# A change to a kernel

A Trainium2 kernel in raw Bass. Each change is traced through the code before it is run; then its result is given, and at the end why.

## The kernel

This version passes the check below. Parts that the changes do not touch are left out, as marked.

~~~python
import math
from contextlib import ExitStack
import concourse.bass as bass
from concourse import mybir
F32 = mybir.dt.float32
F32R = mybir.dt.float32r
I32 = mybir.dt.int32
U32 = mybir.dt.uint32
ALU = mybir.AluOpType
ACT = mybir.ActivationFunctionType
AX = mybir.AxisListType
P = 128
B, S, D = 4, 512, 512
T = B * S
NT = T // P
TB = S // P
KC = D // P
HEADS, HN = 16, 32
QUADS = 4
E = 8
# ... lines 21 to 29 left out
SA, CA, GA, SB_, CB, GB = range(6)
# ... lines 31 to 39 left out
SHARED_FIRST = B - 1
EARLY = 2
class Core:
    def __init__(self, nc, stack, ins, out):
        self.nc, self.stack, self.ins, self.out, self.sems = nc, stack, ins, out, {}
        self.x = None
        self.ident = self.sb("ident", [P, P])
        self.passed = self.sem("waits_passed")
        self.eps = self.sb("eps", [P, 1])
        self.early_scale, self.early_bias = (self.sb(f"early_{n}", [P, EARLY * TB]) for n in ("scale", "bias"))
# ... lines 50 to 54 left out
        self.dispatch1 = nc.dram_tensor("dispatch1", (E * T + SPARE * P, D), F32, kind="Internal").ap()
        self.qk_parts = nc.dram_tensor("qk_parts", (QUADS, B, 4, P, S), F32, kind="Internal").ap()
        self.v_rows = nc.dram_tensor("v_rows", (B, P, TB, D), F32, kind="Internal").ap()
    def sb(self, name, shape, dtype=F32, stack=None):
        return (stack or self.stack).enter_context(self.nc.sbuf_tensor(name, shape, dtype))
    def ps(self, name, shape, stack):
        return stack.enter_context(self.nc.psum_tensor(name, shape, F32))
    def sem(self, name):
        if name not in self.sems:
            self.sems[name] = self.nc.alloc_semaphore(name)
        return self.sems[name]
    def retire(self, *prefixes):
        names = [n for n in self.sems if n.startswith(prefixes)]
        self.nc.clear_and_free_semaphores([self.sems.pop(n) for n in names])
# ... lines 69 to 73 left out
class Modulation:
# ... lines 75 to 82 left out
        self.rows = k.sb("mod_rows_sb", [P, self.BANKS, D], stack=st)
# ... lines 84 to 90 left out
    def place(self, buf, row):
# ... lines 92 to 96 left out
        return sum(len(group) for group in self.groups[:g + 1])
    def load_c(self, eng):
        eng.dma_start(self.c_t[:, :, :, :], self.k.ins["c_t"]).then_inc(self.c_loaded, 16)
    def load_w(self, eng, g):
        for row in self.groups[g]:
# ... lines 102 to 104 left out
            eng.dma_start(self.w[:, self.slot(row), :],
                          self.k.ins["wmod"][6 * row[0] + row[1]]).then_inc(self.w_loaded[g], 16)
# ... lines 107 to 119 left out
    def finish(self, dve, g):
        dve.wait_ge(self.multiplied, g + 1)
        for row in self.groups[g]:
            n = row[1]
            src, dst, sign = self.place(self.psum, row), self.place(self.rows, row), self.place(self.sign, row)
            if n in (CA, CB):
                dve.tensor_scalar(dst, src, 1.0, None, ALU.add).then_inc(self.rows_done, 1)
            elif n in (SA, SB_):
                dve.tensor_copy(dst, src).then_inc(self.rows_done, 1)
            else:
                dve.tensor_scalar(sign, src, 0.0, 2.0, ALU.is_ge, ALU.mult).then_inc(self.half_step, 1)
                dve.wait_ge(self.half_step, self.halves + 1)
                dve.tensor_scalar(sign, sign, -1.0, None, ALU.add).then_inc(self.half_step, 1)
# ... lines 133 to 140 left out
    def store(self, eng, g):
        for row in self.groups[g]:
            eng.wait_ge(self.rows_done, self.order.index(row) + 1)
            eng.dma_start(self.k.mod_rows[row[0], row[1]], self.place(self.rows, row)).then_inc(self.stored[g], 16)
Q_LO, K_HI, Q_HI, K_LO = range(4)
def project_qkv(k):
    nc, ins = k.nc, k.ins
# ... lines 148 to 168 left out
    with ExitStack() as st:
# ... lines 170 to 176 left out
        sd, rstd, shift = (k.sb(f"ln1_{s}", [P, NT], stack=st) for s in ("sd", "rstd", "shift"))
# ... lines 178 to 195 left out
        with nc.Block() as block:
            @block.sync
            def _(sp):
# ... lines 199 to 206 left out
                sp.dma_start(wraw[:, 0:2], ins["wqk"]).then_inc(wqk_loaded, 16)
                sp.dma_start(wraw[:, 2], ins["wv"]).then_inc(wv_loaded, 16)
# ... lines 209 to 235 left out
            def _(act):
                def center(b):
# ... lines 238 to 241 left out
                    for i in range(TB):
                        t = b * TB + i
                        act.activation(x[:, b % 2, i, :], x[:, b % 2, i, :], ACT.Identity, scale=rstd[:, t:t + 1],
                                       bias=shift[:, t:t + 1]).then_inc(centered, 1)
                def take_h(b, c):
# ... lines 247 to 251 left out
                    scale, bias = cols[:, CA, c, b:b + 1], cols[:, SA, c, b:b + 1]
# ... lines 253 to 287 left out
            def _(pool):
                pool.memset(k.ident[:, :], 0.0).then_inc(cleared, 1)
# ... lines 290 to 349 left out
            def _(dve):
                def statistics(b):
                    dve.wait_ge(x_loaded[b % 2], 16 * (b // 2 + 1))
                    tiles = slice(b * TB, (b + 1) * TB)
                    for i in range(TB):
                        dve.bn_stats(stats[:, b * TB + i, :], x[:, b % 2, i, :]).then_inc(stats_done, 1)
                    for i in range(TB):
                        t = b * TB + i
                        dve.wait_ge(stats_done, t + 1)
                        dve.bn_aggr(mean_var[:, t, :], stats[:, t, :]).then_inc(var_done, 1)
                    dve.wait_ge(sd_done, b + 1)
                    dve.reciprocal(rstd[:, tiles], sd[:, tiles]).then_inc(rstd_done, 1)
                    dve.wait_ge(rstd_done, b + 1)
                    dve.scalar_tensor_tensor(out=shift[:, tiles], in0=mean_var[:, tiles, 0], scalar=-1.0,
                                             in1=rstd[:, tiles], op0=ALU.mult, op1=ALU.mult).then_inc(shift_done, 1)
# ... lines 365 to 402 left out
def attention0(k, ctx_t, wproj):
    nc, ins = k.nc, k.ins
# ... lines 405 to 416 left out
    with ExitStack() as st:
# ... lines 418 to 433 left out
        with nc.Block() as block:
            @block.sync
            def _(sp):
# ... lines 437 to 459 left out
                for b in range(B):
                    sp.dma_start(k.x[:, b * TB:(b + 1) * TB, :],
                                 ins["x"][b * S:(b + 1) * S, :].rearrange("(t p) d -> p t d", p=P)).then_inc(x_loaded, 16)
# ... lines 463 to 468 left out
                sp.dma_start(wproj[:, :, :], ins["wproj"]).then_inc(w_loaded, 16)
# ... lines 470 to 472 left out
            def _(pool):
# ... lines 474 to 479 left out
                for g in range(GROUPS):
                    for p in range(2):
                        for a in range(4):
# ... lines 483 to 485 left out
                            pool.tensor_tensor(sums[:, p, a, :], prob[:, 2 * p, a, :], prob[:, 2 * p + 1, a, :],
                                               ALU.add).then_inc(summed, 1)
# ... lines 488 to 493 left out
            def _(pe):
# ... lines 495 to 506 left out
                def turn_max(g):
                    pe.wait_ge(max_done, 8 * g + 8)
                    pe.transpose(max_t[0:16, 0:P], mx[:, :], k.ident[:, :]).then_inc(max_full, 1)
# ... lines 510 to 585 left out
            def _(act):
                def negate(g):
# ... lines 588 to 590 left out
                    act.activation(neg[:, :], max_t[0:16, 0:P], ACT.Copy, scale=-1.0).then_inc(max_negated, 1)
# ... lines 592 to 599 left out
                def weights(g, s):
# ... lines 601 to 605 left out
                    act.activation(prob[:, t, a, :], scT[:, n % 2, :], ACT.Exp, scale=NORM).then_inc(p_ready, 1)
# ... lines 607 to 646 left out
class Room:
    def __init__(self, flat_ap):
        self.flat, self.used = flat_ap, 0
    def fits(self, *shape):
        return self.used + math.prod(shape) <= self.flat.shape[1]
    def take(self, *shape):
        first, self.used = self.used, self.used + math.prod(shape)
        names = " ".join("abc"[:len(shape)])
        return self.flat[:, first:self.used].rearrange(f"p ({names}) -> p {names}", **dict(zip("abc", shape)))
class NormPass:
    def __init__(self, k, st, name, *which, sems, before=0, early=0, place=None, copies=1):
        self.k, self.which, self.before, self.early, self.copies = k, which, before, early, copies
        place = place or (lambda n, *shape: k.sb(f"{name}_{n}", [P, *shape], stack=st))
        self.gate_loaded, self.mod_loaded = k.sem(f"{sems}_gate_loaded"), k.sem(f"{sems}_mod_loaded")
        self.mod = place("mod", 3, D)
        self.delta = place("delta", TB, D)
        self.delta_ready, self.gated, self.added = (k.sem(f"{sems}_{s}") for s in ("delta_ready", "gated", "added"))
# ... lines 664 to 669 left out
        self.stats_done, self.var_done, self.sd_done, self.rstd_done, self.centered, self.scaled, self.h_ready = (
            k.sem(f"{sems}_{s}") for s in ("stats_done", "var_done", "sd_done", "rstd_done", "centered", "scaled", "h_ready"))
    def count(self, b, tiles=0):
        return TB * (self.before + b) + tiles
    def h_tile(self, b, i):
        return self.h[:, b % self.copies * TB + i, :]
    def count_x(self, b, tiles=0):
        return self.count(b - self.early, tiles)
    def load_gate(self, eng, b):
        eng.wait_ge(self.gated, self.count_x(b))
        eng.dma_start(self.mod[:, 0, :], self.k.mod_tile(*self.which[0], b)).then_inc(self.gate_loaded, 16)
    def load_mod(self, eng, b):
        eng.wait_ge(self.h_ready, self.count(b))
        for n in (1, 2):
            eng.dma_start(self.mod[:, n, :], self.k.mod_tile(*self.which[n], b)).then_inc(self.mod_loaded, 16)
    def wait_gate(self, eng, b):
        eng.wait_ge(self.gate_loaded, 16 * (self.before + b - self.early + 1))
    def wait_mod(self, eng, b):
        eng.wait_ge(self.mod_loaded, 32 * (self.before + b + 1))
    def gate(self, pool, b):
        self.wait_gate(pool, b)
        for i in range(TB):
            pool.wait_ge(self.delta_ready, self.count_x(b, i + 1))
            pool.tensor_tensor(self.delta[:, i, :], self.delta[:, i, :], self.mod[:, 0, :],
                               ALU.mult).then_inc(self.gated, 1)
    def add(self, dve, b):
        for i in range(TB):
            x = tile_of(self.k.x, b * TB + i)
            dve.wait_ge(self.gated, self.count_x(b, i + 1))
            dve.tensor_tensor(x, x, self.delta[:, i, :], ALU.add).then_inc(self.added, 1)
    def statistics(self, dve, b):
        wait_alone(dve, self.added, self.count_x(b, TB), self.k.passed)
        for i in range(TB):
            dve.bn_stats(self.stats[:, i, :], tile_of(self.k.x, b * TB + i)).then_inc(self.stats_done, 1)
        wait_alone(dve, self.stats_done, self.count_x(b, TB), self.k.passed)
        for i in range(TB):
            dve.bn_aggr(self.mean_var[:, i, :], self.stats[:, i, :]).then_inc(self.var_done, 1)
    def root(self, act, b):
        act.wait_ge(self.var_done, self.count_x(b, TB))
        act.activation(self.sd[:, :], self.mean_var[:, :, 1], ACT.Sqrt, bias=self.k.eps[:, 0:1]).then_inc(self.sd_done, 1)
    def columns(self, dve, b):
        dve.wait_ge(self.sd_done, self.before + b - self.early + 1)
        dve.wait_ge(self.centered, self.count(b))
        dve.reciprocal(self.rstd[:, :], self.sd[:, :]).then_inc(self.rstd_done, 1)
        dve.wait_ge(self.rstd_done, self.before + b - self.early + 1)
        dve.scalar_tensor_tensor(out=self.bias[:, :], in0=self.mean_var[:, :, 0], scalar=-1.0, in1=self.rstd[:, :],
                                 op0=ALU.mult, op1=ALU.mult).then_inc(self.bias_done, 1)
    def center_by_columns(self, act, b):
        if b >= self.early:
            act.wait_ge(self.bias_done, b - self.early + 1)
        for i in range(TB):
            t = b * TB + i
            scale, bias = ((self.k.early_scale[:, t:t + 1], self.k.early_bias[:, t:t + 1]) if b < self.early else
                           (self.rstd[:, i:i + 1], self.bias[:, i:i + 1]))
            act.activation(self.h_tile(b, i), tile_of(self.k.x, t), ACT.Identity, scale=scale, bias=bias
                           ).then_inc(self.centered, 1)
    def scale(self, pool, b):
        self.wait_mod(pool, b)
        for i in range(TB):
            pool.wait_ge(self.centered, self.count(b, i + 1))
            pool.tensor_tensor(self.h_tile(b, i), self.h_tile(b, i), self.mod[:, 1, :], ALU.mult).then_inc(self.scaled, 1)
    def shift(self, dve, b):
        self.wait_mod(dve, b)
        for i in range(TB):
            dve.wait_ge(self.scaled, self.count(b, i + 1))
            dve.tensor_tensor(self.h_tile(b, i), self.h_tile(b, i), self.mod[:, 2, :], ALU.add).then_inc(self.h_ready, 1)
class RouterPass:
    def __init__(self, k, st, name, w_name, norm, logits, before=0, banks=None, place=None):
        self.k, self.norm, self.logits, self.w_name, self.before = k, norm, logits, w_name, before
        self.w_loaded = k.sem(f"{name}_w_loaded")
        place = place or (lambda n, *shape: k.sb(f"{name}_{n}", [P, *shape], stack=st))
# ... lines 741 to 748 left out
    def load(self, eng):
        eng.dma_start(self.w[:, :, :], self.k.ins[self.w_name]).then_inc(self.w_loaded, 16)
    def tensor(self, pe, b):
# ... lines 752 to 758 left out
        for i in range(TB):
# ... lines 760 to 764 left out
            if i == 0:
                pe.wait_ge(self.logits_taken, self.before + b)
# ... lines 767 to 807 left out
def project_and_experts0(k, ctx_t, wproj, logits, routing):
    nc, ins = k.nc, k.ins
# ... lines 810 to 822 left out
    early_gates, early_shared_loaded = sem("early_gates"), [sem(f"early_shared_loaded{b}") for b in range(EARLY)]
    early_gathered = [sem(f"early_gathered{i}") for i in range(TB)]
    early_first, early_second, early_sum, early_gated, early_added = (
        sem(f"early_{n}") for n in ("first", "second", "sum", "gated", "added"))
# ... lines 827 to 838 left out
    with ExitStack() as st:
        def sb(n, shape, dtype=F32):
            return k.sb(f"e0_{n}", shape, dtype, stack=st)
# ... lines 842 to 862 left out
        norm = NormPass(k, st, "n0", (0, GA), (0, CB), (0, SB_), sems="norm_a")
        router = RouterPass(k, st, "r0", "gate_w", norm, logits, banks=(
# ... lines 865 to 879 left out
        place = total
        pos, row, keep = (sb(f"route_{n}", [P, 2, NT]) for n in ("pos", "row", "keep"))
        base, counts = sb("route_base", [P, 2, E]), sb("route_counts", [P, 2, E])
        FIRST, LAST = SHARED_FIRST, B + E - 1
# ... lines 884 to 907 left out
        def by_filling(eng, v, tiles):
# ... lines 909 to 912 left out
            def choose(steps):
                with eng.If(filled > 4 * P):
                    steps(5)
                with eng.Else():
                    steps(4)
# ... lines 918 to 922 left out
        with nc.Block() as block:
            @block.sync
            def _(sp):
                def load_x(v, tiles):
                    sp.dma_start(x_raw[:, 0:tiles, :], region((k.h_rows0, k.dispatch), v, tiles)).then_inc(x_loaded, 16)
                def load_branch(w):
                    sp.dma_start(wub_raw[:, :], of_expert(ins["wu_b2"], w)).then_inc(branch_loaded, 16)
                def load_weights(w, g):
                    for raw, name in ((w1_raw, "w1"), (w2_raw, "w2")):
                        sp.dma_start(raw[:, g % 2, :, :].rearrange("p c n -> p (c n)"),
                                     of_expert(ins[name][:, g], w)).then_inc(w_loaded[g % 2], 16)
# ... lines 934 to 961 left out
                def clear_rows(v):
                    sp.wait_ge(zeros_ready, 1)
                    rows = k.dispatch1[0:E * T, :].rearrange("(r p n) d -> r p n d", r=E, p=P)[bass.ds(v - FIRST, 1)]
# ... lines 965 to 967 left out
                def load_early():
                    sp.wait_ge(router.logits_taken, B)
                    sp.wait_ge(xt_full, KC * (LAST + 1))
                    sp.wait_ge(y_stored, 16 * EARLY)
                    for b in range(EARLY):
                        sp.dma_start(norm.mod[:, b, :], k.mod_tile(0, GB, b)).then_inc(early_gates, 16)
# ... lines 974 to 978 left out
                sp.dma_start(bias[:, :], ins["bproj"].broadcast_to([P, D])).then_inc(proj_loaded, 16)
# ... lines 980 to 982 left out
                sp.dma_start(wd_raw[:, :, :], ins["wd"]).then_inc(small_loaded, 16)
                sp.dma_start(b1[:, :], ins["b1"]).then_inc(small_loaded, 16)
# ... lines 985 to 1005 left out
            def _(pool):
                def gather(t):
                    if t == 0:
                        pool.wait_ge(y_stored, 16 * LAST)
                    if t >= TB:
                        pool.wait_ge(early_second, t - TB + 1)
                    for c in range(2):
                        pool.indirect_dma_start(
                            out=early_rows[c][t % TB], out_offset=None, in_=k.expert_out,
                            in_offset=bass.IndirectOffsetOnAxis(ap=routing.gather_row[:, c, t:t + 1], axis=0),
                        ).then_inc(early_gathered[t % TB], 16)
                def gate(t):
                    if t == 0:
                        pool.wait_ge(early_gates, 16 * EARLY)
                    pool.wait_ge(early_sum, t + 1)
                    delta = norm.delta[:, t % TB, :]
                    pool.tensor_tensor(delta, delta, norm.mod[:, t // TB, :], ALU.mult).then_inc(early_gated, 1)
# ... lines 1023 to 1057 left out
            def _(pe):
                def turn(v, tiles, c, first=False):
                    before = splits(v)
                    if c == 0:
                        pe.wait_ge(x_loaded, 16 * v + 16)
                        if first:
                            pe.wait_ge(router.t_taken, TB)
# ... lines 1065 to 1067 left out
                    else:
                        pe.wait_ge(xt_split, before + c - 1)
# ... lines 1070 to 1078 left out
                def body(v, w, tiles, after):
# ... lines 1080 to 1155 left out
                    choose = by_filling(pe, v, tiles)
# ... lines 1157 to 1166 left out
                def count():
                    pe.wait_ge(tables, 5)
                    pe.wait_ge(onehot_done, 2)
                    pe.wait_ge(router.logits_taken, B)
# ... lines 1171 to 1188 left out
            def _(act):
                def take_x(v, tiles):
                    for c in order(tiles):
                        if c is None:
                            act.wait_ge(xt5_full, v - (FIRST - 1))
# ... lines 1194 to 1197 left out
                def first_product(t):
# ... lines 1199 to 1201 left out
                    act.activation(norm.delta[:, t % TB, :], early_rows[0][t % TB], ACT.Copy,
                                   scale=routing.weight[:, 0, t:t + 1]).then_inc(early_first, 1)
                def center(b):
                    act.wait_ge(router.t_full, router.count(b))
                    act.wait_ge(stored, 16 * TB * b)
                    norm.center_by_columns(act, b)
                def body(v, w, tiles, after):
                    def take(a, dst, width, bias, used):
                        parts = halves(used)
                        for i, (n, rows) in enumerate(parts):
                            wait_alone(act, h_full, 2 * (STEPS * v + a + 1) + i + 1 - len(parts), k.passed)
                            act.activation(dst[:, rows], hb[0:width, i, 0:n], ACT.Gelu,
                                           bias=bias).then_inc(gelu_done, 2 // len(parts))
# ... lines 1215 to 1224 left out
                    def steps(used):
# ... lines 1226 to 1239 left out
                        if isinstance(v, int) and v == LAST:
# ... lines 1241 to 1244 left out
                            act.wait_ge(early_var, EARLY * TB)
# ... lines 1246 to 1251 left out
                    choose = by_filling(act, v, tiles)
# ... lines 1253 to 1261 left out
                    for t in range(tiles):
                        last = act.copy(y_sb[:, t, :], y[:, t, :])
                    last.then_inc(y_taken, 1)
# ... lines 1265 to 1278 left out
            def _(dve):
# ... lines 1280 to 1294 left out
                def split_x(v, tiles):
                    for c in order(tiles):
                        if c is None:
                            dve.wait_ge(xt5_hi, v - (FIRST - 1))
# ... lines 1299 to 1341 left out
                def step(ins):
                    routing.steps += 1
                    ins.then_inc(step_done, 1)
# ... lines 1345 to 1352 left out
                def chances():
                    dve.wait_ge(iota_done, 2)
                    dve.wait_ge(router.logits_taken, B)
# ... lines 1356 to 1358 left out
                def choices():
# ... lines 1360 to 1364 left out
                    for t in range(NT):
                        last = dve.max(best[:, t, :], logits[:, t, :])
# ... lines 1367 to 1370 left out
                    for t in range(NT):
                        last = dve.max_index(index[:, t, :], best[:, t, :], logits[:, t, :])
# ... lines 1373 to 1381 left out
                def rows():
# ... lines 1383 to 1421 left out
                def early_sums(t):
                    delta = norm.delta[:, t % TB, :]
                    dve.wait_ge(early_first, t + 1)
                    dve.scalar_tensor_tensor(out=delta, in0=early_rows[1][t % TB], scalar=routing.weight[:, 1, t:t + 1],
                                             in1=delta, op0=ALU.mult, op1=ALU.add).then_inc(early_second, 1)
                    dve.wait_ge(early_shared_loaded[t // TB], 16)
                    dve.wait_ge(early_second, t + 1)
                    dve.scalar_tensor_tensor(out=delta, in0=early_shared[t // TB][:, t % TB, :], scalar=0.2, in1=delta,
                                             op0=ALU.mult, op1=ALU.add).then_inc(early_sum, 1)
                def early_residual(t):
                    dve.wait_ge(early_gated, t + 1)
                    dve.tensor_tensor(k.x[:, t, :], k.x[:, t, :], norm.delta[:, t % TB, :], ALU.add).then_inc(early_added, 1)
# ... lines 1434 to 1482 left out
class Combine:
    def __init__(self, k, place, routing, source, norm, shared):
        self.k, self.routing, self.source, self.norm, self.shared = k, routing, source, norm, shared
        self.rows = place("rows", 2, TB, D)
# ... lines 1487 to 1490 left out
    def load_shared(self, eng, b):
        eng.wait_ge(self.norm.delta_ready, self.norm.count_x(b))
        eng.dma_start(self.shared_rows[:, :, :],
                      self.shared[bass.ds(b, 1), 0:S, :].rearrange("a (t p) d -> p (a t) d", p=P)
                      ).then_inc(self.shared_loaded, 16)
    def gather(self, pool, b):
        pool.wait_ge(self.norm.delta_ready, self.norm.count_x(b))
        for c in range(2):
            for i in range(TB):
                pool.indirect_dma_start(
                    out=self.rows[:, c, i, :], out_offset=None, in_=self.source,
                    in_offset=bass.IndirectOffsetOnAxis(ap=self.routing.gather_row[:, c, b * TB + i:b * TB + i + 1], axis=0),
                ).then_inc(self.gathered[c], 16)
    def weight(self, c, b, i):
        return self.routing.weight[:, c, bass.ds(b * TB + i, 1)]
    def first_products(self, act, b):
        act.wait_ge(self.norm.added, self.norm.count_x(b))
        act.wait_ge(self.gathered[0], 16 * TB * (b - self.norm.early + 1))
        for i in range(TB):
            act.activation(self.norm.delta[:, i, :], self.rows[:, 0, i, :], ACT.Copy,
                           scale=self.weight(0, b, i)).then_inc(self.first, 1)
    def sum(self, dve, b):
        delta = self.norm.delta
        dve.wait_ge(self.gathered[1], 16 * TB * (b - self.norm.early + 1))
        for i in range(TB):
            dve.wait_ge(self.first, TB * (b - self.norm.early) + i + 1)
            dve.scalar_tensor_tensor(out=delta[:, i, :], in0=self.rows[:, 1, i, :], scalar=self.weight(1, b, i),
                                     in1=delta[:, i, :], op0=ALU.mult, op1=ALU.add).then_inc(self.second, 1)
        dve.wait_ge(self.shared_loaded, 16 * (b - self.norm.early + 1))
        for i in range(TB):
            dve.wait_ge(self.second, TB * (b - self.norm.early) + i + 1)
            dve.scalar_tensor_tensor(out=delta[:, i, :], in0=self.shared_rows[:, i, :], scalar=0.2,
                                     in1=delta[:, i, :], op0=ALU.mult, op1=ALU.add
                                     ).then_inc(self.norm.delta_ready, 1)
class Routing1:
# ... lines 1526 to 1528 left out
        def sb(n, shape, dtype=F32):
            return k.sb(f"rt1_{n}", shape, dtype, stack=st)
# ... lines 1531 to 1546 left out
    def step(self, dve, ins):
        self.steps += 1
        ins.then_inc(self.step_done, 1)
# ... lines 1550 to 1569 left out
    def subtract_top(self, dve, b, router):
        dve.wait_ge(router.logits_taken, router.before + b + 1)
        top = self.stat[:, 0, :]
        self.step(dve, dve.tensor_reduce(top, self.of(b), AX.X, ALU.max))
        dve.tensor_tensor(self.of(b), self.of(b), top.rearrange("p (t a) -> p t a", a=1).broadcast_to([P, TB, E]),
                          ALU.subtract).then_inc(self.exp_in, 1)
# ... lines 1576 to 1578 left out
    def choose(self, dve, b):
        dve.wait_ge(self.exp_out, b + 1)
        for t in range(TB):
            last = dve.max(self.best[:, t, :], self.of(b)[:, t, :])
        self.step(dve, last)
        for t in range(TB):
            last = dve.max_index(self.index[:, t, :], self.best[:, t, :], self.of(b)[:, t, :])
        self.step(dve, last)
        self.step(dve, dve.tensor_copy(self.index_f[:, :, :], self.index[:, :, :]))
        ids = self.iotas_f[:, 0:E].rearrange("p (e a) -> p e a", a=1).broadcast_to([P, E, TB])
        for c in range(2):
            chosen = self.index_f[:, :, c].rearrange("p (a t) -> p a t", a=1).broadcast_to([P, E, TB])
            dve.tensor_tensor(self.onehot[:, :, c, :], ids, chosen, ALU.is_equal).then_inc(self.onehot_done, 1)
        both, inv = self.stat[:, 1, :], self.stat[:, 2, :]
        self.step(dve, dve.tensor_tensor(both, self.best[:, :, 0], self.best[:, :, 1], ALU.add))
        self.step(dve, dve.reciprocal(inv, both))
        for c in range(2):
            self.step(dve, dve.tensor_tensor(self.routing.weight[:, c, b * TB:(b + 1) * TB], self.best[:, :, c], inv,
                                             ALU.mult))
# ... lines 1598 to 1605 left out
    def rows(self, dve, b):
# ... lines 1607 to 1615 left out
        step(dve, dve.tensor_tensor_scan(line(self.incl), self.running.rearrange("p e n -> p (e n)"), line(self.total),
                                         0.0, ALU.mult, ALU.add))
        step(dve, dve.tensor_tensor(places(self.rows_of), places(self.incl), places(self.total), ALU.subtract))
        step(dve, dve.tensor_tensor(line(self.rows_of), line(self.rows_of), self.psum[:, 0, :], ALU.add))
        step(dve, dve.tensor_tensor(places(self.rows_of), places(self.rows_of),
                                    self.base.rearrange("p (e a) -> p e a", a=1).broadcast_to([P, E, self.PLACES]), ALU.add))
        step(dve, dve.tensor_tensor(places(self.rows_of), places(self.rows_of), places(self.onehot), ALU.mult))
        step(dve, dve.tensor_reduce(self.row.rearrange("p k t -> p (k t)"),
                                    self.rows_of.rearrange("p e k t -> p (k t) e"), AX.X, ALU.add))
        dve.tensor_copy(self.routing.gather_row[:, :, b * TB:(b + 1) * TB], self.row[:, :, :]).then_inc(self.rows_done, 1)
        step(dve, dve.tensor_tensor(self.base[:, :], self.base[:, :], self.incl[:, :, 1, TB - 1], ALU.add))
    def scatter(self, pool, b, norm):
        pool.wait_ge(self.rows_done, b + 1)
        for i in range(TB):
            for c in range(2):
                pool.indirect_dma_start(
                    out=self.k.dispatch1,
                    out_offset=bass.IndirectOffsetOnAxis(ap=self.routing.gather_row[:, c, b * TB + i:b * TB + i + 1], axis=0),
                    in_=norm.h_tile(b, i), in_offset=None, bounds_check=self.k.dispatch1.shape[0] - 1, oob_is_err=False,
# ... lines 1635 to 1637 left out
    def tiles(self, dve, sb, tile_expert, weights):
# ... lines 1639 to 1644 left out
        step(dve, dve.tensor_scalar(counts_i[:, :], counts[:, 0, :], float(P - 1), None, ALU.add))
        step(dve, dve.tensor_scalar(counts_i[:, :], counts_i[:, :], P.bit_length() - 1, None, ALU.logical_shift_right))
        step(dve, dve.tensor_copy(counts[:, 1, :], counts_i[:, :]))
        step(dve, dve.tensor_tensor_scan(starts[:, 1:], self.ones[:, 0:E], counts[:, 1, :], 0.0, ALU.mult, ALU.add))
# ... lines 1649 to 1652 left out
        step(dve, dve.tensor_reduce(te[:, :], cmp[:, :, :], AX.X, ALU.add))
        step(dve, dve.tensor_scalar(tile_expert[:, 0, :], te[:, :], -1.0, float(E - 1), ALU.add, ALU.min))
        step(dve, dve.tensor_scalar(tile_expert[:, 1, :], te[:, :], float(weights.FIRST + 1), float(weights.all_loaded),
# ... lines 1656 to 1658 left out
        step(dve, dve.tensor_tensor(starts_at[:, :], number, starts_at[:, :], ALU.subtract))
        step(dve, dve.tensor_scalar(te[:, :], te[:, :], float(NT), float(-NT), ALU.mult, ALU.add))
        step(dve, dve.tensor_tensor(tile_expert[:, 2, :], te[:, :], starts_at[:, :], ALU.add))
def attention1_and_routing(k, routing, logits, weights, tile_expert):
    nc = k.nc
    def sem(n):
        return k.sem(f"a1_{n}")
    BANKS = 4
    full = [sem(f"full{i}") for i in range(BANKS)]
    free = [sem(f"free{i}") for i in range(BANKS)]
    max_done, negated, inv_done, prob_done = sem("max_done"), sem("negated"), sem("inv_done"), sem("prob_done")
# ... lines 1670 to 1681 stand in the diff
        router = RouterPass(k, st, "r1", "wr", norm2, logits, before=B, place=place_of("r1"))
        route = Routing1(k, st, routing, logits)
        h_t, prob, prob_t = place("h_t", KC, S), place("prob", KC, D), place("prob_t", KC, D)
        dummy = k.sb("a1_dummy", [P, 1], stack=st)
        mx = k.sb("a1_max", [P, KC], stack=st)
        neg = k.sb("a1_neg_max", [P, KC], stack=st)
# ... lines 1688 to 1694 stand in the diff
            eng.wait_ge(full[n], turn(kind, b) + 1)
        def wait_free(pe, kind, n, b):
            pe.wait_ge(free[n], turn(kind, b))
        def wait_taken(pe, kind, b):
            for n in range(4):
                pe.wait_ge(free[n], turn(kind, b) + 1)
        with nc.Block() as block:
# ... lines 1702 to 1707 stand in the diff
                combine.load_shared(sp, EARLY)
                norm1.load_gate(sp, EARLY)
# ... lines 1710 to 1735 stand in the diff
                route.scatter(pool, B - 1, norm2)
                for b in (B - 2, B - 1):
                    route.wait_scattered(pool, b)
            @block.tensor
            def _(pe):
                def turn_and_score(b):
                    pe.wait_ge(norm1.h_ready, norm1.count(b, TB))
# ... lines 1743 to 1754 stand in the diff
                    pe.wait_ge(prob_done, KC * b + KC)
                    for c in range(KC):
                        wait_free(pe, "probT", c, b)
                        for n in range(KC):
                            mm = pe.transpose(ps[:, c, n * P:(n + 1) * P], prob[:, n, c * P:(c + 1) * P], k.ident[:, :])
                        mm.then_inc(full[c], 1)
                    wait_taken(pe, "probT", b)
                    for i in range(TB):
                        for c in range(KC):
                            mm = pe.matmul(ps[:, i, :], h_t[:, c, i * P:(i + 1) * P], prob_t[:, c, :],
                                           start=(c == 0), stop=(c == KC - 1))
                        mm.then_inc(full[i], 1)
                    if not last:
                        turn_and_score(b + 1)
                    if b > 0:
                        route.count(pe, b - 1)
                    router.tensor(pe, b)
                turn_and_score(0)
                for b in range(B):
                    body(b, b == B - 1)
                route.count(pe, B - 1)
            @block.scalar
            def _(act):
                def take_turned(b):
                    for c in range(KC):
                        wait_full(act, "hT", c, b)
                        act.copy(h_t[:, c, :], ps[:, c, :]).then_inc(free[c], 1)
                def exponentials(b):
                    for n in range(KC):
                        act.wait_ge(negated, KC * b + n + 1)
# ... lines 1785 to 1807 stand in the diff
                        router.wait_h_free(act, b - 1)
                        route.wait_scattered(act, b - 2)
                    norm2.center_by_columns(act, b)
                    if not last:
                        exponentials(b + 1)
                    else:
                        act.activation(dummy[:, :], k.eps[:, :], ACT.Exp).then_inc(exp_ready, 1)
                    router.scalar(act, b)
# ... lines 1816 to 1834 stand in the diff
                        wait_full(dve, "scores", n, b)
                        dve.tensor_reduce(mx[:, n:n + 1], ps[:, n, :], AX.X, ALU.max).then_inc(max_done, 1)
                        dve.wait_ge(max_done, KC * b + n + 1)
                        dve.tensor_scalar(neg[:, n:n + 1], mx[:, n:n + 1], -1.0, None, ALU.mult).then_inc(negated, 1)
                    for n in range(KC):
                        dve.wait_ge(free[n], turn("scores", b) + 1)
                    dve.reciprocal(inv[:, :], total[:, :]).then_inc(inv_done, 1)
                    dve.wait_ge(inv_done, b + 1)
# ... lines 1843 to 1852 stand in the diff
                    for i in range(TB):
                        wait_full(dve, "ctx", i, b)
                        dve.tensor_tensor(norm2.delta[:, i, :], ps[:, i, :], norm2.mod[:, 0, :], ALU.mult
                                          ).then_inc(free[i], 1)
                    for i in range(TB):
                        dve.wait_ge(free[i], turn("ctx", b) + 1)
                    dve.sem_inc(norm2.delta_ready, TB)
                    dve.sem_inc(norm2.gated, TB)
                    norm2.add(dve, b)
                    norm2.statistics(dve, b)
                    if b > 0:
                        route.rows(dve, b - 1)
                    norm2.columns(dve, b)
                    norm2.shift(dve, b)
                for b in range(B):
                    body(b, b == B - 1)
                route.subtract_top(dve, B - 1, router)
                route.choose(dve, B - 1)
                route.rows(dve, B - 1)
# ... lines 1872 to 1892 stand in the diff
    def load_gate_up(self, eng):
        n = self.FIRST * KC * 2
        eng.dma_start(self.gate_up[:, 0:n, :], self.k.ins["wgu"][:, 0:n, :]).then_inc(self.gate_up_loaded, 16)
    def load_others(self, eng, experts):
# ... lines 1897 to 1902 stand in the diff
    NCH = FULL + 1
    def sem(n):
        return k.sem(f"e1_{n}")
    x_in, x_out = [sem(f"x_loaded{i}") for i in range(2)], [sem(f"y_stored{i}") for i in range(2)]
    xt_full, xt_taken, g_full, u_full, silu_done, h_ready = (
        sem("xt_full"), sem("xt_taken"), sem("g_full"), sem("u_full"), sem("silu_done"), sem("h_ready"))
    ht_full, ht_taken, y_full, y_taken = sem("ht_full"), sem("ht_taken"), sem("y_full"), sem("y_taken")
    with ExitStack() as st:
        def sb(n, shape, dtype=F32):
            return k.sb(f"e1_{n}", shape, dtype, stack=st)
        x = sb("x", [P, 2, D])
# ... lines 1914 to 1918 left out
        pt = k.ps("e1_xt_psum", [P, KC, P], st)
        pgu = k.ps("e1_gu_psum", [P, 4, D], st)
        ph = k.ps("e1_ht_psum", [P, 4, P], st)
        py = k.ps("e1_y_psum", [P, D], st)
        def rows(eng, buf, q, p):
            at = eng.value_load(tile_expert[0:1, 2, bass.ds(2 * q + p, 1)], min_val=0, max_val=E * NT + SPARE - 1)
            return buf.rearrange("(t p) d -> t p d", p=P)[bass.ds(at, 1)].rearrange("a p d -> (a p) d")
        def after(q, p):
            return (q, 1) if p == 0 else (q + 1, 0)
        def before(q, p):
            return (q, 0) if p == 1 else (q - 1, 1)
        LAST = divmod(TILES1 - 1, 2)
# ... lines 1931 to 1938 left out
        with nc.Block() as block:
            @block.sync
            def _(sp):
                def load(q, p, first=False):
                    if not first:
                        sp.wait_ge(xt_full, 2 * q + p - 1)
                    sp.dma_start(x[:, p, :], rows(sp, k.dispatch1, q, p)).then_inc(x_in[p], 16)
                load(0, 0, first=True)
                load(0, 1, first=True)
                weights.load_others(sp, range(weights.FIRST, weights.FIRST + 2))
                load(1, 0)
                weights.load_others(sp, range(weights.FIRST + 2, weights.FIRST + 4))
                load(1, 1)
                weights.load_others(sp, range(weights.FIRST + 4, E))
# ... lines 1953 to 1957 left out
            def _(pool):
                def store(q, p):
                    pool.wait_ge(y_taken, 2 * q + p + 1)
                    pool.dma_start(rows(pool, k.dispatch1, q, p), y_sb[:, p, :]).then_inc(x_out[p], 16)
# ... lines 1962 to 1968 left out
            def _(pe):
                pe.wait_ge(weights.gate_up_loaded, 16)
                pe.wait_ge(weights.down_loaded, 32)
                def expert(q, p):
                    return pe.value_load(tile_expert[0:1, 0, bass.ds(2 * q + p, 1)], min_val=0, max_val=E - 1)
                def wait_weights(q, p):
                    pe.wait_ge(weights.others_loaded,
                               pe.value_load(tile_expert[0:1, 1, bass.ds(2 * q + p, 1)], min_val=0,
                                             max_val=weights.all_loaded))
                def turn_x(q, p):
                    pe.wait_ge(x_in[p], 16 * (q + 1))
                    pe.wait_ge(xt_taken, 2 * q + p)
                    for c in range(KC):
                        mm = pe.transpose(pt[:, c, :], x[:, p, c * P:(c + 1) * P], k.ident[:, :])
# ... lines 1983 to 1997 left out
                def down(q, p, e):
# ... lines 1999 to 2026 left out
            def _(act):
# ... lines 2028 to 2049 left out
                act.wait_ge(weights.others_loaded, weights.all_loaded)
            @block.vector
            def _(dve):
                def take_h(q, p):
# ... lines 2054 to 2057 left out
                    dve.tensor_copy(ht[0:REST, p, FULL, :], ph[0:REST, FULL, :]).then_inc(ht_taken, 1)
# ... lines 2059 to 2069 left out
def combine_to_output(k, routing):
# ... lines 2071 to 2075 left out
    with ExitStack() as st:
        gates = k.sb("out_gates", [P, B, D], stack=st)
        rows = k.sb("out_rows", [P, B, 2, TB, D], stack=st)
# ... lines 2079 to 2081 left out
        with nc.Block() as block:
            @block.sync
            def _(sp):
                for b in range(B):
                    sp.dma_start(gates[:, b, :], k.mod_tile(1, GB, b)).then_inc(gates_loaded, 16)
# ... lines 2087 to 2102 left out
            def _(act):
                for b in range(B):
# ... lines 2105 to 2107 left out
                    for i in range(TB):
                        act.activation(delta[:, b % 2, i, :], rows[:, b, 0, i, :], ACT.Copy,
                                       scale=weight(0, b * TB + i)).then_inc(first, 1)
            @block.vector
            def _(dve):
                dve.wait_ge(gates_loaded, 16 * B)
                for b in range(B):
                    d = delta[:, b % 2]
                    for i in range(TB):
                        t = b * TB + i
                        dve.wait_ge(first, t + 1)
                        dve.scalar_tensor_tensor(out=d[:, i, :], in0=rows[:, b, 1, i, :], scalar=weight(1, t),
                                                 in1=d[:, i, :], op0=ALU.mult, op1=ALU.add).then_inc(second, 1)
# ... lines 2121 to 2123 left out
                    for i in range(TB):
                        t = b * TB + i
                        dve.wait_ge(gated, NT + t + 1)
                        dve.tensor_tensor(k.x[:, t, :], k.x[:, t, :], d[:, i, :], ALU.add).then_inc(added, 1)
def program(nc, ins, out):
    with ExitStack() as stack:
# ... lines 2130 to 2143 left out
        with ExitStack() as weight_stack:
            weights = Experts1Weights(k, weight_stack)
# ... lines 2146 to 2184 left out
def kernel(**inputs):
# ... lines 2186 to 2190 left out
    ins = {n[3:]: nc.dram_tensor(n, a.shape, mybir.dt.from_np(a.dtype), kind="ExternalInput").ap()
# ... lines 2192 to 2196 left out
~~~

## The check

Each version is built for the chip and then run in the instruction-level simulator with its race detector on. The run must end, and the outputs must be finite and agree with the reference within bounds. A version can fail by a data race, a semaphore race, a deadlock, NaN or inf, wrong values, a read of memory that it has not written, or a refusal by the build. The simulator fills memory that was never written with NaN and refuses most reads of bytes that still belong to an earlier tile.

## Change 1, to the kernel above

~~~diff
--- before.py
+++ after.py
@@ -1670,12 +1670,15 @@
     exp_ready = sem("exp_ready")
     KINDS = ("hT", "scores", "probT", "ctx")
     with ExitStack() as st:
-        room = Room(weights.not_yet_loaded())
+        rooms = [Room(flat_ap) for flat_ap in weights.not_yet_loaded()]
         def place(n, *shape):
-            return room.take(*shape) if room.fits(*shape) else k.sb(f"a1_{n}", [P, *shape], stack=st)
+            for room in rooms:
+                if room.fits(*shape):
+                    return room.take(*shape)
+            return k.sb(f"a1_{n}", [P, *shape], stack=st)
         def place_of(name):
             return lambda n, *shape: place(f"{name}_{n}", *shape)
-        norm1 = NormPass(k, st, "n1", (0, GB), (1, CA), (1, SA), sems="norm_a", before=B, early=EARLY, place=place_of("n1"))
+        norm1 = NormPass(k, st, "n1", (0, GB), (1, CA), (1, SA), sems="norm_a", before=B, early=EARLY, place=place_of("n1"), copies=2)
         norm2 = NormPass(k, st, "n2", (1, GA), (1, CB), (1, SB_), sems="norm_b", place=place_of("n2"), copies=2)
         combine = Combine(k, place_of("c0"), routing, k.expert_out, norm1,
                           shared=k.shared_out.rearrange("(r q) d -> r q d", q=S))
@@ -1688,7 +1691,6 @@
         total = k.sb("a1_total", [P, KC], stack=st)
         inv = k.sb("a1_inv", [P, KC], stack=st)
         ps = k.ps("a1_psum", [P, BANKS, D], st)
-        h = norm1.h
         def turn(kind, b):
             return 4 * b + KINDS.index(kind)
         def wait_full(eng, kind, n, b):
@@ -1702,6 +1704,7 @@
             @block.sync
             def _(sp):
                 norm1.load_mod(sp, 0)
+                norm1.load_mod(sp, 1)
                 norm2.load_gate(sp, 0)
                 norm2.load_mod(sp, 0)
                 router.load(sp)
@@ -1710,26 +1713,27 @@
                 weights.load_first(sp)
                 for b in range(B):
                     last = b == B - 1
+                    if b + 2 < B:
+                        norm1.load_mod(sp, b + 2)
                     if not last:
-                        norm1.load_mod(sp, b + 1)
                         norm2.load_gate(sp, b + 1)
-                    if EARLY < b + 2 < B:
-                        norm1.load_gate(sp, b + 2)
-                        combine.load_shared(sp, b + 2)
+                    if EARLY < b + 3 < B:
+                        norm1.load_gate(sp, b + 3)
+                        combine.load_shared(sp, b + 3)
                     if not last:
                         norm2.load_mod(sp, b + 1)
             @block.gpsimd
             def _(pool):
                 norm1.scale(pool, 0)
+                norm1.scale(pool, 1)
                 combine.gather(pool, EARLY)
                 route.tables(pool)
                 for b in range(B):
-                    if b + 1 < B:
-                        if b + 1 >= EARLY:
-                            norm1.gate(pool, b + 1)
-                        norm1.scale(pool, b + 1)
-                    if EARLY < b + 2 < B:
-                        combine.gather(pool, b + 2)
+                    if b + 2 < B:
+                        norm1.gate(pool, b + 2)
+                        norm1.scale(pool, b + 2)
+                    if EARLY < b + 3 < B:
+                        combine.gather(pool, b + 3)
                     norm2.scale(pool, b)
                     if b > 0:
                         route.scatter(pool, b - 1, norm2)
@@ -1743,12 +1747,13 @@
                     for c in range(KC):
                         wait_free(pe, "hT", c, b)
                         for i in range(TB):
-                            mm = pe.transpose(ps[:, c, i * P:(i + 1) * P], h[:, i, c * P:(c + 1) * P], k.ident[:, :])
+                            mm = pe.transpose(ps[:, c, i * P:(i + 1) * P], norm1.h_tile(b, i)[:, c * P:(c + 1) * P], k.ident[:, :])
                         mm.then_inc(full[c], 1)
                     for n in range(KC):
                         wait_free(pe, "scores", n, b)
                         for i in range(TB):
-                            mm = pe.matmul(ps[:, n, :], h[:, i, n * P:(n + 1) * P], h[:, i, :],
+                            h = norm1.h_tile(b, i)
+                            mm = pe.matmul(ps[:, n, :], h[:, n * P:(n + 1) * P], h,
                                            start=(i == 0), stop=(i == TB - 1))
                         mm.then_inc(full[n], 1)
                 def body(b, last):
@@ -1785,24 +1790,25 @@
                         act.activation(prob[:, n, :], ps[:, n, :], ACT.Exp, bias=neg[:, n:n + 1],
                                        accum_out=total[:, n:n + 1]).then_inc(free[n], 1)
                 norm1.center_by_columns(act, 0)
+                norm1.center_by_columns(act, 1)
                 take_turned(0)
                 exponentials(0)
                 for b in range(B):
                     last = b == B - 1
-                    if not last and b + 1 >= EARLY:
-                        combine.first_products(act, b + 1)
+                    if b + 2 < B:
+                        combine.first_products(act, b + 2)
                     for c in range(KC):
                         wait_full(act, "probT", c, b)
                         act.copy(prob_t[:, c, :], ps[:, c, :]).then_inc(free[c], 1)
                     if b > 0:
                         route.exponentials(act, b - 1)
                     if not last:
-                        if b + 1 >= EARLY:
-                            norm1.root(act, b + 1)
+                        take_turned(b + 1)
+                    if b + 2 < B:
+                        norm1.root(act, b + 2)
                         for n in range(4):
                             wait_full(act, "scores", n, b)
-                        norm1.center_by_columns(act, b + 1)
-                        take_turned(b + 1)
+                        norm1.center_by_columns(act, b + 2)
                     norm2.root(act, b)
                     if b >= 2:
                         router.wait_h_free(act, b - 1)
@@ -1816,19 +1822,8 @@
                 route.exponentials(act, B - 1)
             @block.vector
             def _(dve):
-                def front(b):
-                    if b >= EARLY:
-                        combine.sum(dve, b)
-                        norm1.add(dve, b)
-                        norm1.statistics(dve, b)
-                    if b > 1:
-                        route.subtract_top(dve, b - 2, router)
-                    if b >= EARLY:
-                        norm1.columns(dve, b)
-                    norm1.shift(dve, b)
-                    if b > 1:
-                        route.choose(dve, b - 2)
-                front(0)
+                norm1.shift(dve, 0)
+                norm1.shift(dve, 1)
                 route.begin(dve)
                 def body(b, last):
                     for n in range(KC):
@@ -1843,10 +1838,16 @@
                     for n in range(KC):
                         dve.tensor_scalar(prob[:, n, :], prob[:, n, :], inv[:, n:n + 1], None,
                                           ALU.mult).then_inc(prob_done, 1)
-                    if not last:
-                        front(b + 1)
-                    else:
+                    if b + 2 < B:
+                        combine.sum(dve, b + 2)
+                        norm1.add(dve, b + 2)
+                        norm1.statistics(dve, b + 2)
+                    if b > 0:
                         route.subtract_top(dve, b - 1, router)
+                    if b + 2 < B:
+                        norm1.columns(dve, b + 2)
+                        norm1.shift(dve, b + 2)
+                    if b > 0:
                         route.choose(dve, b - 1)
                     dve.wait_ge(norm2.added, norm2.count(b))
                     norm2.wait_gate(dve, b)
@@ -1872,21 +1873,23 @@
                 route.tiles(dve, lambda n, shape, dtype=F32: k.sb(f"rt1_{n}", shape, dtype, stack=st), tile_expert, weights)
 class Experts1Weights:
     FULL, REST = INNER // P, INNER % P
-    FIRST = 1
+    FIRST, DOWN_FIRST = 1, E // 2
     def __init__(self, k, st):
         self.k = k
         self.gate_up_loaded, self.down_loaded = k.sem("e1_gate_up_loaded"), k.sem("e1_down_loaded")
         self.others_loaded = k.sem("e1_others_loaded")
-        self.all_loaded = 16 * (E - self.FIRST)
+        self.all_loaded = 16 * (E - self.FIRST + E - self.DOWN_FIRST)
         self.down = k.sb("e1_wd", [P, E * self.FULL, D], stack=st)
         self.down_rest = k.sb("e1_wd_rest", [self.REST, E, D], stack=st)
     def load_down(self, eng):
-        for name, buf in (("wd1", self.down), ("wd1_rest", self.down_rest)):
-            eng.dma_start(buf[:, :, :], self.k.ins[name]).then_inc(self.down_loaded, 16)
+        n = self.DOWN_FIRST * self.FULL
+        eng.dma_start(self.down[:, 0:n, :], self.k.ins["wd1"][:, 0:n, :]).then_inc(self.down_loaded, 16)
+        eng.dma_start(self.down_rest[:, :, :], self.k.ins["wd1_rest"]).then_inc(self.down_loaded, 16)
     def place_gate_up(self, st):
         self.gate_up = self.k.sb("e1_wgu", [P, E * KC * 2, INNER], stack=st)
     def not_yet_loaded(self):
-        return self.gate_up[:, self.FIRST * KC * 2:, :].rearrange("p a n -> p (a n)")
+        return (self.gate_up[:, self.FIRST * KC * 2:, :].rearrange("p a n -> p (a n)"),
+                self.down[:, self.DOWN_FIRST * self.FULL:, :].rearrange("p a n -> p (a n)"))
     def load_first(self, eng):
         self.load_gate_up(eng)
         self.load_down(eng)
@@ -1897,6 +1900,9 @@
         for e in experts:
             rows = slice(e * KC * 2, (e + 1) * KC * 2)
             eng.dma_start(self.gate_up[:, rows, :], self.k.ins["wgu"][:, rows, :]).then_inc(self.others_loaded, 16)
+            if e >= self.DOWN_FIRST:
+                rows = slice(e * self.FULL, (e + 1) * self.FULL)
+                eng.dma_start(self.down[:, rows, :], self.k.ins["wd1"][:, rows, :]).then_inc(self.others_loaded, 16)
 def experts1(k, weights, tile_expert):
     nc = k.nc
     FULL, REST = weights.FULL, weights.REST
~~~

### Trace

1. The diff, hunk by hunk.
- Placement: `rooms` becomes two flat areas, the late `gate_up` and the upper half of `down`. `norm1` gets `copies=2`, so its `h` has 8 tiles.
- `h = norm1.h` goes; PE reads `norm1.h_tile(b, i)` instead.
- SP: `load_mod` runs two batches ahead, and `load_gate`/`load_shared` three.
- Pool: `scale(0)` and `scale(1)` come first, then `gate`/`scale(b + 2)` and `gather(b + 3)`.
- ACT: `center_by_columns` for 0 and 1 come first. In the loop come `first_products(b + 2)`, the probT copies, `take_turned(b + 1)`, `root(b + 2)`, the scores wait and `center_by_columns(b + 2)`.
- DVE: `front` is removed; `shift(0)` and `shift(1)` come first. `body(b)` has sum, add, statistics, columns and shift for `b + 2` ahead of the ctx take.
- Weights: `DOWN_FIRST = 4`; `all_loaded` becomes 16*(7+4) = 176; `down` is loaded in two parts.

2. Rooms and bytes. The second area is `self.down[:, self.DOWN_FIRST * self.FULL:, :]`. `load_down` now writes only rows `0:n` with `n = DOWN_FIRST * FULL`, so it is disjoint from that area. The upper half is written by `load_others`, issued in `experts1` after the attention block. `take` advances `used`, so two tiles never share bytes. `fits` falls through to a fresh tile. The free-dimension growth is 4*512*4 = 8 KiB for `h`. The room sizes depend on INNER, which is left out, so no total can be formed.

3. Does `h` slot reuse race? `h_tile(b, i)` is slot `b % 2 * 4 + i`. `center_by_columns(2)` writes slots 0 to 3, last read by PE in the transposes and scores of batch 0. ACT waits `wait_full(act, "scores", n, b)` for all four n at b=0 before it. `full[n]` is raised by the last scores matmul of the bank, and the Trainium skill states that matmuls complete in program order, so the transposes before it are finished too. Pool's `scale` and DVE's `shift` of batch 0 precede PE through `h_ready`. The slot is safe to rewrite.

4. Modulation loads. `load_mod(1)` waits `h_ready >= 4*(4+1) = 20`, which is all of `shift(0)`. That shift comes after `scale(0)` through `scaled`, so `mod[:, 1]` and `mod[:, 2]` are free. `load_mod(2)` waits 24, `load_mod(3)` waits 28. `wait_mod(1)` asks 32*6 = 192, and only one batch of loads is in flight on that semaphore at a time, so the count cannot be filled by a later load. `load_gate(3)` waits `gated >= 4*(4+3-2) = 20`, which is `gate(2)`. SP reaches none of these before its producers can run, as far as SP's own order is concerned.

5. The start on the other queues. ACT centres 0 and 1 with no wait, since b < `early`. Pool scales 0, then 1 after `load_mod(1)`. DVE shifts 0, then 1, bringing `h_ready` to 24. PE passes `h_ready >= count(0, TB) = 20` and does hT(0) and scores(0). ACT does `take_turned(0)` (`free[c]` = 1) and `exponentials(0)` (`free[n]` = 2). DVE computes `mx`, `neg`, `inv` and `prob`. PE writes probT(0). ACT, at b=0, must first finish `first_products(2)`: `added >= count_x(2) = 16`, which is what the earlier pass left, and the gather for batch 2, issued by Pool at the start. It then copies probT, giving `free[c]` = 3.

6. What does PE do next? `wait_taken(pe, "probT", 0)` needs `free >= turn("probT",0)+1 = 3`, which is met. ctx(0) fills `ps[:, i, :]`, with `full[i]` = 4. Then `turn_and_score(1)`: `h_ready >= 24` is met, and then `wait_free(pe, "hT", c, b)` is `free[c] >= turn("hT", 1) = 4`. The fourth increment of each bank comes only from the ctx take on DVE, `dve.tensor_tensor(norm2.delta[:, i, :], ps[:, i, :], ...).then_inc(free[i], 1)`. PE therefore stands until DVE takes ctx(0).

7. What does DVE do before it takes ctx(0)? `body(0)`, with `b + 2 = 2 < 4`, runs `combine.sum(dve, 2)`, `norm1.add(dve, 2)` after Pool's `gate(2)`, and `norm1.statistics(dve, 2)`. Pool's order permits this: `gate(2)` precedes `scale(2)`. Then comes `norm1.columns(dve, 2)`: `dve.wait_ge(self.sd_done, self.before + b - self.early + 1)` = 4+2-2+1 = 5. The fifth increment is `norm1.root(act, 2)`; the earlier pass accounts for four. The ctx take stands after this and after `norm1.shift(dve, 2)`.

8. When does ACT reach `root(2)`? After the probT copies at b=0 (`route.exponentials` is skipped), ACT executes `take_turned(1)`. Its first line is `wait_full(act, "hT", c, b)`, i.e. `full[0] >= turn("hT",1)+1 = 5`. `full[0]` stands at 4 until PE finishes the hT(1) transposes, and `norm1.root(act, b + 2)` is printed after `take_turned(b + 1)`. The skill calls ScalarE's queue strict FIFO, so `root(2)` does not pass the earlier wait.

9. The cycle: ACT `take_turned(1)` waits for PE hT(1); PE hT(1) waits for `free[c] = 4` from DVE's ctx take; DVE stands at `columns(2)` on `sd_done = 5`; that comes from ACT's `root(2)`, behind `take_turned(1)`. Could a different starting value of `sd_done` break it? Even then `norm1.shift(dve, 2)` waits `scaled >= 4*6+1 = 25`, from Pool's `scale(2)`, which needs `centered` from `center_by_columns(act, 2)`, also behind `take_turned(1)`. Both arms lead to the same ACT wait. No other printed line raises `free` for ctx; the kernel above and the diff together print the whole ACT loop and the DVE body up to the ctx take.

10. How did the old order avoid this? ACT did `root(b + 1)` and `center_by_columns(b + 1)` ahead of `take_turned(b + 1)`, so DVE's `front(b + 1)` could finish and then take ctx(b). Moving `take_turned` ahead of `root` while DVE still keeps columns and shift ahead of the ctx take closes the loop.

11. Remaining place: `tile_expert[:, 1]` is capped with `all_loaded`, now 176, and `load_others` raises 16*11 = 176, so the totals agree. The operators of that `tensor_scalar` are left out, so the intermediate counts stay open; this code runs only at the end of DVE's section of the attention block, after its loop over b.

12. Weighing. The cycle of steps 6 to 9 is met in the first trip, on every schedule, since each wait is fixed by queue order and counts. No earlier race or out-of-bounds read appears. The forecast is a hang in `attention1_and_routing` at b=0, with ACT, PE and DVE waiting on one another.

Verdict before the run: it deadlocks (chance of passing: 3 in 100).

### Result

The version deadlocked.

~~~text
DeadlockException: Deadlock detected!
simulate(): machine quiescent with 50 timeline(s) still parked — deadlock:
  core 0 I-12526: parked on SemWait { wait: SyncWait { sync_type: semaphore, id: 122, ant_name: Some("norm_b_gated"), wait_mode: sem_ge_imm, wait_value: Some(4), wait_reg: None }, receive_overhead_ns: 0 }
  core 0 I-12614: parked on SemWait { wait: SyncWait { sync_type: semaphore, id: 181, ant_name: Some("norm_a_centered"), wait_mode: sem_ge_imm, wait_value: Some(25), wait_reg: None }, receive_overhead_ns: 35 }
  core 0 I-12888: parked on SemWait { wait: SyncWait { sync_type: semaphore, id: 109, ant_name: Some("a1_free0"), wait_mode: sem_ge_imm, wait_value: Some(4), wait_reg: None }, receive_overhead_ns: 29 }
[cut]
~~~

## Trying a fix

Steps 6 to 9 found it. The cut message shows PE at `a1_free0` 4 for hT(1), Pool's `scale(2)` at `norm_a_centered` 25, and SP's `norm2.load_gate(sp, 1)` at `norm_b_gated` 4. ACT's early `take_turned(b + 1)` must follow `root` and `center_by_columns`.

~~~diff
--- before.py
+++ after.py
@@ -1803,6 +1803,4 @@
                     if b > 0:
                         route.exponentials(act, b - 1)
-                    if not last:
-                        take_turned(b + 1)
                     if b + 2 < B:
                         norm1.root(act, b + 2)
@@ -1810,4 +1808,6 @@
                             wait_full(act, "scores", n, b)
                         norm1.center_by_columns(act, b + 2)
+                    if not last:
+                        take_turned(b + 1)
                     norm2.root(act, b)
                     if b >= 2:
~~~

ACT now reaches `root(2)` and `center_by_columns(2)` before it waits for hT(1). DVE can finish `columns(2)` and `shift(2)` and take ctx(0), which raises `free` to 4 for PE. Batch 3 follows the same order, and its gate and modulation loads precede their uses. The scores wait still guards the `h` slots, and no count changes. The remaining risk is a second fault in `experts1`, where the operators behind `tile_expert[:, 1]` are left out. Chance of passing: 88 in 100.

The patched version passed the check.

The run confirms that the patched version completes with right values in the simulator; it was not run on a chip. The patch cures the fault and gives up only the early `take_turned(b + 1)`. Batches two ahead, `copies=2` and the second room stay, though no hunk was tested alone. The try's "must follow" is too strong: by the printed waits, taking ctx before `norm1.columns` on DVE would also open the cycle, untried.

## Why change 1 failed

An increment behind a wait on an in-order queue cannot help that wait along, however indirectly. The rule comes from the code's queue order and counts. The starting kernel had root and centring ahead of `take_turned(b + 1)`; what they need from DVE and PE stands ahead of the ctx take, and none of it needs the turned copies. The Trainium skill calls the queues of ScalarE and VectorE strict FIFO and keeps TensorE's matmuls in program order, so a chip should hang too; not run.

The trace in hindsight. The forecast was right. Steps 6 to 9 decided it and hold. The counts recompute: hT, scores, probT and ctx raise each bank four times per batch. Pool's park in `scale(2)` is step 9's second arm; it also shows `gate(2)` was passed, since Pool runs it first. Step 7's "the earlier pass accounts for four" rests on left-out calls, and the printed message does not show whether DVE stood at `columns` or `shift`; step 9 covers both. Step 11's "capped with `all_loaded`" rests on left-out operators, but the patched version passed with them. The space left open in step 2 is settled for this build, since the simulator ran.

To carry over. When a wait is added or moved earlier on one engine's in-order queue, list the increments now standing behind it, and check whether the producer of that wait depends, through the other engines, on any of them.
